# Four cross-attention blocks with LSTM, mixtures of experts and quantised output

A Trainium2 kernel in Tile, and a series of changes to it. Each change is traced through the code, then its result is given.

The kernel keeps all tokens in `xtok` and updates them layer by layer, first with an LSTM and its experts, then in a tail of three more attention layers, two of them with experts. In the tail, Python generators emit work in pieces, and `weave` interleaves an expert generator (`picked` or `moe`) with the attention and normalisation pieces of other batches. Pools give each tag a fixed number of slots: three each for the streamed `up` and `down` weights, three for `xT`, four for gathered `rows`, and eight PSUM banks split over `up`, `down`, `side` and `acc`. Data dependencies and slot releases are tracked automatically, and `Ordered` additionally holds the tail's tensor-engine instructions to program order, so the order in which `weave` emits pieces is the order of their matmuls.

## The inputs

The reference program's inputs, by name, type and shape:

~~~text
x: float32 [4, 512, 256]
ctx_1024: float32 [4, 64, 256]
mask_BxS_ff1: float32 [4, 512]
mask_BxS2_ik0: int32 [4, 64]
g_xattn: float32 [4]
g_ffn: float32 [4]
L0_xattn_Wf: float32 [256, 256]
L0_xattn_Wh: float32 [256, 256]
L0_xattn_b_att: float32 [256]
L0_xattn_v: float32 [256]
L0_xattn_W_ih0: float32 [1024, 512]
L0_xattn_W_hh0: float32 [1024, 256]
L0_xattn_b_ih0: float32 [1024]
L0_xattn_b_hh0: float32 [1024]
L0_xattn_W_ih1: float32 [1024, 256]
L0_xattn_W_hh1: float32 [1024, 256]
L0_xattn_b_ih1: float32 [1024]
L0_xattn_b_hh1: float32 [1024]
L0_ffn_w1: float32 [8, 256, 1024]
L0_ffn_b1: float32 [8, 1024]
L0_ffn_w2: float32 [8, 1024, 256]
L0_ffn_b2: float32 [8, 256]
L0_ffn_wr: float32 [256, 8]
L0_ffn_br: float32 [8]
L1_xattn_Wq_c: float32 [256, 256]
L1_xattn_bq_c: float32 [256]
L1_xattn_Wk_s: float32 [256, 256]
L1_xattn_bk_s: float32 [256]
L1_xattn_Wv_s: float32 [256, 256]
L1_xattn_bv_s: float32 [256]
L1_xattn_Wq_s: float32 [256, 256]
L1_xattn_bq_s: float32 [256]
L1_xattn_Wk_c: float32 [256, 256]
L1_xattn_bk_c: float32 [256]
L1_xattn_Wv_c: float32 [256, 256]
L1_xattn_bv_c: float32 [256]
L1_xattn_Wg: float32 [256, 512]
L1_xattn_bg: float32 [256]
L1_ffn_router_w: float32 [256, 8]
L1_ffn_w1: float32 [8, 256, 512]
L1_ffn_w3: float32 [8, 256, 512]
L1_ffn_w2: float32 [8, 512, 256]
L2_xattn_Ws: float32 [256, 256]
L2_xattn_W: float32 [256, 256]
L2_xattn_w: float32 [256, 1]
L2_xattn_b: float32 [1, 256]
L2_xattn_Wcw: float32 [1, 256]
L2_xattn_bcw: float32 [1]
L2_xattn_Wcb: float32 [1, 256]
L2_xattn_bcb: float32 [1]
L2_ffn_Wr: float32 [256, 8]
L2_ffn_br: float32 [8]
L2_ffn_W1: float32 [8, 256, 1024]
L2_ffn_b1: float32 [8, 1024]
L2_ffn_W2: float32 [8, 1024, 256]
L2_ffn_b2: float32 [8, 256]
L3_xattn_Wq: float32 [1024, 256]
L3_xattn_Wk: float32 [1024, 256]
L3_xattn_Wv: float32 [1024, 256]
L3_xattn_Wo: float32 [256, 1024]
L3_xattn_bo: float32 [256]
L3_ffn_rhs: float32 [256, 256]
~~~

## The kernel

This version passes the check below. Parts that the changes do not touch are left out, as marked.

~~~python
from collections import deque
from contextlib import ExitStack
import numpy as np
import concourse.bass as bass
import concourse.tile as tile
from concourse import bass_isa, mybir
from concourse._compat import with_exitstack
from concourse.bass import ds, ts
from concourse.masks import make_identity
FP = mybir.dt.float32
BF = mybir.dt.bfloat16
I32 = mybir.dt.int32
AF = mybir.ActivationFunctionType
ALU = mybir.AluOpType
AX = mybir.AxisListType
PSUM = bass.MemoryType.PSUM
P = 128
NB, S, D = 4, 512, 256
SC = 64
NT = NB * S
NJ = NT // P
TPB = S // P
TB = 64
NBLK = S // TB
KD = D // P
NE = 8
SLOT_A, SLOT_B, SLOT_C = 1, 2, 2
ROUND = 1.5 * 2.0**23
F_MOE = (1024, 512, 1024)
class Net:
    def __init__(self, ctx, tc, a):
        self.tc, self.nc, self.a = tc, tc.nc, a
        nc = self.nc
        keep = ctx.enter_context(tc.tile_pool(name="keep", bufs=1))
        self.keep = keep
        self.xtok = keep.tile([P, NJ, D], FP, name="xtok")
        xv = a["x"].rearrange("(j p) d -> p j d", p=P)
        for b in range(NB):
            nc.sync.dma_start(self.xtok[:, ts(b, TPB), :], xv[:, ts(b, TPB), :])
        self.ident = keep.tile([P, P], FP, name="ident")
        make_identity(nc, self.ident)
        self.eps = keep.tile([P, 1], FP, name="eps")
        nc.vector.memset(self.eps, 1e-5)
        graw = keep.tile([P, 2, 4], FP, name="graw")
        nc.sync.dma_start(graw[:, 0, :], a["g_xattn"].partition_broadcast(P))
        nc.sync.dma_start(graw[:, 1, :], a["g_ffn"].partition_broadcast(P))
        self.gate = keep.tile([P, 2, 4], FP, name="gate")
        nc.scalar.activation(self.gate, graw, AF.Tanh)
        self.before = keep.tile([P, NE, NE], FP, name="before")
        nc.gpsimd.memset(self.before, 1.0)
        nc.gpsimd.affine_select(
            out=self.before, in_=self.before, compare_op=ALU.is_gt, fill=0.0, base=0,
            pattern=[[1, NE], [-1, NE]], channel_multiplier=0,
        )
        self.weights = ctx.enter_context(tc.tile_pool(name="weights", bufs=3))
        self.ready = {part: deque() for part in ("up", "down")}
        self.coming = {part: deque() for part in ("up", "down")}
        self.expect(0, NBLK)
    def expect(self, layer, times):
        for part in self.coming.values():
            part.extend((layer, e) for _ in range(times) for e in range(NE))
    def context(self):
        nc = self.nc
        self.ctxT = self.keep.tile([P, KD, NB * SC], FP, name="ctxT")
        with self.tc.tile_pool(name="ctxp", bufs=1) as pool, self.tc.tile_pool(
            name="ctxps", bufs=2, space=PSUM
        ) as psp:
            c = pool.tile([P, 2, D], FP, name="c")
            nc.sync.dma_start(c, self.a["ctx"].rearrange("(h p) d -> p h d", p=P))
            for k in range(KD):
                ps = psp.tile([P, 2, P], FP, name="ps")
# ... lines 72 to 74 left out
    def fetch(self, part=None):
        nc, a = self.nc, self.a
        for part in (part,) if part else ("up", "down"):
            if not self.coming[part]:
                continue
            layer, e = self.coming[part].popleft()
            if part == "down":
                w = self.weights.tile([P, F_MOE[layer] // P, D], FP, name=f"down_{layer}_{e}", tag="down")
                nc.sync.dma_start(w, a[f"L{layer}_w2"][e])
            else:
                w = self.weights.tile([P, 2048], FP, name=f"up_{layer}_{e}", tag="up")
                w = w.rearrange("p (k f) -> p k f", k=KD)
                nc.sync.dma_start(w, a[f"L{layer}_w1"][e])
            self.ready[part].append((layer, e, w))
    def take(self, part, layer, e):
        got = self.ready[part].popleft()
        assert got[:2] == (layer, e)
        return got[2]
def mm(nc, out, pairs):
    pairs = list(pairs)
    for i, (l, r) in enumerate(pairs):
        nc.tensor.matmul(out, lhsT=l, rhs=r, start=i == 0, stop=i == len(pairs) - 1)
def bc(ap, axis, n):
    ap = ap.unsqueeze(axis)
    shape = list(ap.shape)
    shape[axis] = n
    return ap.to_broadcast(shape)
class Later:
    ENGINES = ("PE", "ACT", "DVE", "POOL", "SP")
    KINDS = ("soon", "chain", "bulk", "down")
    LAG = {"PE": 0, "ACT": 1, "DVE": 1, "POOL": 2, "SP": 4}
    BUFFERS = {"up": 2, "down": 2, "xn": 2, "g2": 1, "h": 2, "block": 2}
    def __init__(self, net):
        self.net = net
        self.queues = {e: {k: deque() for k in self.KINDS} for e in self.ENGINES}
        self.step = self.place = 0
        self.lag = True
        self.taken = {k: deque(maxlen=n) for k, n in self.BUFFERS.items()}
        self.table = None
# ... lines 114 to 155 left out
    def left(self):
        return sum(len(q) for qs in self.queues.values() for q in qs.values())
# ... lines 158 to 166 left out
def lstm(net):
    tc, nc, a = net.tc, net.nc, net.a
    with ExitStack() as st:
        big = st.enter_context(tc.tile_pool(name="l_big", bufs=1))
        w = {}
        w["fw"] = fw = big.tile([P, 2, 1024], FP, name="fw")
        w["whh"] = whh = big.tile([P, 2, 1024], FP, name="whh")
        w["wh"] = wh = big.tile([P, 2, 256], FP, name="wh")
        w["wie"] = wie = big.tile([P, KD, 8, P], FP, name="wie")
        w["w1"] = w1 = big.tile([P, 2, 8, P], FP, name="w1")
        w["b1"] = b1 = big.tile([P, 8], FP, name="b1")
        w["fproj"] = fproj = big.tile([P, 2, 2, 2, SC], FP, name="fproj")
        w["vrep"] = vrep = big.tile([P, 2, 32], FP, name="vrep")
        w["own"] = own = big.tile([P, 2, NB], FP, name="own")
        w["h0"] = h0 = big.tile([P, 2, NB], FP, name="h0")
        w["mv"] = mv = big.tile([P, NJ, 2], FP, name="mv")
        w["rstd"] = rstd = big.tile([P, NJ], FP, name="rstd")
        w["gate"] = big.tile([P, 1], FP, name="hgate")
        w["spare"] = big.tile([P, 2], FP, name="spare")
        with tc.tile_pool(name="l_set", bufs=1) as pool, tc.tile_pool(
            name="l_setps", bufs=2, space=PSUM
        ) as psp:
            wia = pool.tile([P, KD, 1024], FP, name="wia")
            wf = pool.tile([P, KD, 2, P], FP, name="wf")
            w1b = pool.tile([P, 2, 8, P], FP, name="w1b")
            small = pool.tile([P, 36], FP, name="small")
            bsum = pool.tile([P, 8], FP, name="bsum")
            ones = pool.tile([P, P], FP, name="ones")
            diag = pool.tile([P, 8, P], FP, name="diag")
# ... lines 196 to 239 left out
            for c in range(2):
                ps = psp.tile([P, 512], FP, name="ps")
# ... lines 242 to 246 left out
            for pr in range(2):
                for q in range(4):
                    ps = psp.tile([P, 256], FP, name="ps")
# ... lines 250 to 253 left out
            stats = pool.tile([P, NJ, 6], FP, name="ln_stats")
# ... lines 255 to 259 left out
        ctx = dict(
            one=st.enter_context(tc.tile_pool(name="l_one", bufs=1)),
            two=st.enter_context(tc.tile_pool(name="l_two", bufs=2)),
            step=st.enter_context(tc.tile_pool(name="l_step", bufs=2)),
            ps=st.enter_context(tc.tile_pool(name="l_ps", bufs=1, space=PSUM)),
            up=st.enter_context(tc.tile_pool(name="l_up", bufs=2, space=PSUM)),
            down=st.enter_context(tc.tile_pool(name="l_down", bufs=2, space=PSUM)),
        )
        recurrence(net, w, ctx)
def recurrence(net, w, pools):
# ... lines 270 to 273 left out
    ps = {
        "a": psp.tile([P, 64], FP, name="psa"),
        "f": psp.tile([P, 256], FP, name="psf"),
        "r": [psp.tile([P, SC], FP, name=f"psr{p}") for p in range(2)],
# ... lines 278 to 280 left out
    ga = [one.tile([P, 6, 2, NB], FP, name=f"ga{i}") for i in range(2)]
# ... lines 282 to 289 left out
    for t in range(S):
# ... lines 291 to 294 left out
        if v == 0:
            n = t // TB
            assert n < 3 or all(x["at"] for x in used[n - 3])
            hb = two.tile([P, 2, TB, NB], FP, name="hb", bufs=3)
            cb = two.tile([P, 2, TB, NB], FP, name="cb", bufs=3)
# ... lines 300 to 306 left out
def norm_x(net, later, w, pools, xb, i):
    nc = net.nc
    dst = xb[i] = pools["two"].tile([P, KD, NB, P], FP, name="xb")
    w.setdefault("_xb", {})
    for b in range(NB):
        j = b * TPB + i
        box = {}
        def normal(j=j, box=box):
            box["xn"] = pools["two"].tile([P, D], FP, name="xn")
# ... lines 316 to 319 left out
        def turn(box=box):
            box["ps"] = pools["up"].tile([P, KD, P], FP, name="ps_xt", tag="up")
            for k in range(KD):
                yield nc.tensor.transpose(box["ps"][:, k, :], box["xn"][:, ts(k, P)], net.ident)
        def out(b=b, box=box):
            yield nc.scalar.copy(dst[:, :, b, :], box["ps"])
# ... lines 326 to 328 left out
def gates_of_block(net, later, w, pools, xb, ge, n):
    nc = net.nc
    i, off = n // 4, 32 * (n % 4)
    for half in range(2):
        box = {}
        head = last = None
        for q in range(2):
            for k in range(KD):
                def part(q=q, k=k, half=half, box=box):
                    if not box:
                        box["ps"] = pools["up"].tile([P, 2, 256], FP, name="ps_ge", tag="up")
# ... lines 340 to 349 left out
        def out(half=half, box=box):
            if half == 0:
                ge[n] = pools["two"].tile([P, 1024], FP, name="ge")
# ... lines 353 to 363 left out
def load_moe0(net, pool):
    nc, a = net.nc, net.a
    m = {}
    m["wr"] = pool.tile([P, KD, NE], FP, name="m0_wr")
    nc.sync.dma_start(m["wr"], a["L0_wr"])
    m["br"] = pool.tile([P, NE], FP, name="m0_br")
    nc.sync.dma_start(m["br"], a["L0_br"].partition_broadcast(P))
    m["b1"] = pool.tile([P, NE, 8], FP, name="m0_b1")
    nc.sync.dma_start(m["b1"], a["L0_b1"])
    m["b2"] = pool.tile([NE, D], FP, name="m0_b2")
    nc.sync.dma_start(m["b2"], a["L0_b2"])
    return m
def block_tasks(net, later, w, m, pools, n, hb, cb):
# ... lines 377 to 380 left out
    def chain(*a, **k):
        return later.add(*a, kind="chain", **k)
    def load():
        box["xh"] = two.tile([P, 2, D], FP, name="xh")
# ... lines 385 to 390 left out
    for gp in range(4):
        cell = {}
        head = last = None
        for gc in (2 * gp, 2 * gp + 1):
            for c in range(2):
                def part(gc=gc, c=c, cell=cell):
                    if not cell:
                        cell["ps"] = up.tile([P, 2, 256], FP, name="ps_c", tag="up")
# ... lines 399 to 404 left out
        def act(gp=gp, cell=cell):
            if gp == 0:
                box["g"] = one.tile([P, 8, 256], FP, name="g2")
# ... lines 408 to 422 left out
    def act():
        g = box["g"]
        yield nc.scalar.activation(g[:, 4:6], g[:, 0:2], AF.Tanh, scale=0.25)
# ... lines 426 to 437 left out
    for p in range(2):
        cell = {}
        def turn(p=p, cell=cell):
            cell["ps"] = up.tile([P, 2, P], FP, name="ps_ht", tag="up")
            for c in range(2):
                yield nc.tensor.transpose(
                    cell["ps"][:, c, :], box["g"][:, c, ts(p, P)], net.ident
                )
# ... lines 446 to 451 left out
        def total(p=p):
            if p == 0:
                box["st"] = two.tile([P, 2, 6], FP, name="st")
                box["mv"] = two.tile([P, 2, 2], FP, name="mv2")
# ... lines 456 to 461 left out
    def root():
        box["rs"] = two.tile([P, 2], FP, name="rs")
        later.table = "sqrt"
        yield nc.scalar.activation(box["rs"], box["mv"][:, :, 1], AF.Sqrt, bias=net.eps)
# ... lines 466 to 468 left out
    for p in range(2):
        cell = {}
        def normal(p=p, cell=cell):
            cell["xn"] = two.tile([P, D], FP, name="xn")
# ... lines 473 to 476 left out
        def turn(cell=cell):
            cell["ps"] = up.tile([P, KD, P], FP, name="ps_xt", tag="up")
            for k in range(KD):
                yield nc.tensor.transpose(cell["ps"][:, k, :], cell["xn"][:, ts(k, P)], net.ident)
        def out(p=p, cell=cell):
            if p == 0:
                box["x"] = two.tile([P, KD, 256], FP, name="xm")
            yield nc.scalar.copy(box["x"][:, :, ts(p, P)], cell["ps"])
# ... lines 485 to 487 left out
    def logits():
        box["pr"] = up.tile([P, 2, NE], FP, name="ps_route", tag="up")
# ... lines 490 to 496 left out
    def tile(name, *shape):
        box[name] = two.tile([P, *shape], FP, name=f"r_{name}")
        return box[name]
# ... lines 500 to 522 left out
    def turn():
        box["pc"] = up.tile([NE, 2, P], FP, name="ps_ct", tag="up")
        for p in range(2):
            yield nc.tensor.transpose(box["pc"][:, p, :], box["comb"][:, p, :], net.ident)
    def out():
        box["cT"] = two.tile([NE, 256], FP, name="cT")
        yield nc.scalar.copy(box["cT"], box["pc"].rearrange("p b t -> p (b t)"))
# ... lines 530 to 532 left out
    for p in range(2):
        cell = {}
        def prod(p=p, cell=cell):
            cell["ps"] = down.tile([P, D], FP, name="ps_b2", tag="down")
# ... lines 537 to 539 left out
        def put(p=p, cell=cell):
            xj = box["xh"][:, p, :]
            yield nc.vector.tensor_add(xj, xj, cell["ps"])
        q = chain("PE", prod, [t], takes=["down"])
        chain("DVE", put, [q], frees=[("down", q)])
    def first(e, ex):
        gs = []
        for fp in range(4):
            cell = {}
            def part(f, k, cell=cell):
                if "w" not in ex:
                    ex["w"] = net.take("up", 0, e)
                if not cell:
                    cell["ps"] = up.tile([P, 2, 256], FP, name="ps_up", tag="up")
# ... lines 554 to 557 left out
            def act(fp=fp, cell=cell):
                if fp == 0:
                    ex["h"] = two.tile([P, 8, 256], FP, name="h", tag="h")
# ... lines 561 to 571 left out
    def second(e, ex):
        gs = []
        for p in range(2):
            cell = {}
            def part(f, p=p, cell=cell):
                if "down" not in ex:
                    ex["down"] = net.take("down", 0, e)
                if not cell:
                    cell["ps"] = down.tile([P, D], FP, name="ps_down", tag="down")
                yield nc.tensor.matmul(
                    cell["ps"], lhsT=ex["h"][:, f, ts(p, P)], rhs=ex["down"][:, f, :],
                    start=f == 0, stop=f == 7,
                )
            def put(p=p, cell=cell):
                xj = box["xh"][:, p, :]
                yield nc.vector.scalar_tensor_tensor(
                    xj, cell["ps"], box["comb"][:, p, e : e + 1], xj, ALU.mult, ALU.add
                )
            gs.append(([lambda f=f, part=part: part(f) for f in range(8)], put))
        return gs
# ... lines 592 to 630 left out
def lstm_step(net, sp, ps, w, later, ge, t, h, hnew, cnew, ga, ganext):
# ... lines 632 to 641 left out
    hw = sp.tile([P, 2, 32], FP, name="hw")
# ... lines 643 to 650 left out
    e = sp.tile([P, 2, 2, 2, SC], FP, name="e")
# ... lines 652 to 666 left out
    stat = sp.tile([P, 2, 3], FP, name="stat")
    al = sp.tile([P, 2, SC], FP, name="al")
    alT = sp.tile([P, 2, 32], FP, name="alT")
    alb = sp.tile([P, 2, NB], FP, name="alb")
# ... lines 671 to 690 left out
    gt = sp.tile([P, 8, 32], FP, name="gt")
# ... lines 692 to 697 left out
    u = sp.tile([P, 2, 2, NB], FP, name="u")
# ... lines 699 to 703 left out
    tcn = sp.tile([P, 2, NB], FP, name="tcn")
# ... lines 705 to 712 left out
def weave(main, side, ratio):
    due = 0.0
    for _ in main:
        due += ratio
        while due >= 1:
            due -= 1
            next(side, None)
    for _ in side:
        pass
def run(pieces):
    for _ in pieces:
        pass
def chain(*gens):
    for g in gens:
        yield from g
class InOrder:
    def __init__(self, tc, engine):
        self.tc, self.engine = tc, engine
    def __getattr__(self, name):
        fn = getattr(self.engine, name)
        return lambda *a, **k: self.tc.keep_in_program_order(fn(*a, **k))
class Ordered:
    def __init__(self, tc):
        self.nc, self.tensor = tc.nc, InOrder(tc, tc.nc.tensor)
    def __getattr__(self, name):
        return getattr(self.nc, name)
class Tail:
    def __init__(self, net, ctx):
        tc = net.tc
        self.net, self.nc = net, Ordered(tc)
        self.norm_pool = ctx.enter_context(tc.tile_pool(name="t_norm", bufs=2))
        self.moe_pool = ctx.enter_context(tc.tile_pool(name="t_moe", bufs=2))
        self.up = ctx.enter_context(tc.tile_pool(name="t_up", bufs=3, space=PSUM))
        self.down = ctx.enter_context(tc.tile_pool(name="t_down", bufs=2, space=PSUM))
        self.side = ctx.enter_context(tc.tile_pool(name="t_side", bufs=2, space=PSUM))
        self.acc = ctx.enter_context(tc.tile_pool(name="t_acc", bufs=1, space=PSUM))
    def ps(self, *shape):
        return self.side.tile(list(shape), FP, name="ps_side", tag="side")
def norm(t, b, out, turned=True):
    net, pool = t.net, t.norm_pool
    nc = t.nc
    stats = pool.tile([P, TPB, 6], FP, name="ln_stats")
    mv = pool.tile([P, TPB, 2], FP, name="ln_mv")
# ... lines 756 to 758 left out
    rstd = pool.tile([P, TPB], FP, name="ln_rstd")
# ... lines 760 to 762 left out
    xn = out["xn"] = pool.tile([P, TPB, D], FP, name="xn")
# ... lines 764 to 769 left out
    if turned:
        xT = out["xT"] = pool.tile([P, KD, S], FP, name="xT", bufs=3)
        for k in range(KD):
            ps = t.ps(P, TPB, P)
            for i in range(TPB):
                nc.tensor.transpose(ps[:, i, :], xn[:, i, ts(k, P)], net.ident)
            src = ps.rearrange("p i t -> p (i t)")
            if k:
                nc.scalar.copy(xT[:, k, :], src)
            else:
                nc.vector.tensor_copy(xT[:, k, :], src)
            yield
def load_router(net, layer, pool):
    nc, a = net.nc, net.a
    m = {"wr": pool.tile([P, KD, NE], FP, name=f"wr{layer}")}
    nc.sync.dma_start(m["wr"], a[f"L{layer}_wr"])
    if layer == 2:
        for n, shape in (("br", [P, NE]), ("b1", [P, NE, F_MOE[2] // P]), ("b2", [NE, D])):
            m[n] = pool.tile(shape, FP, name=f"m2_{n}")
# ... lines 789 to 791 left out
def ranked(t, layer, m, xT, rank, key):
# ... lines 793 to 795 left out
    for i in range(TPB):
        mm(nc, ps[:, i, :], ((xT[:, k, ts(i, P)], m["wr"][:, k, :]) for k in range(KD)))
    lg = pool.tile([P, TPB, NE], FP, name="lg")
    if layer == 1:
# ... lines 800 to 803 left out
    mx = pool.tile([P, TPB], FP, name="mx")
    nc.vector.tensor_reduce(mx, lg, AX.X, ALU.max)
    nc.vector.tensor_sub(key, lg, bc(mx, 2, NE))
    nc.scalar.activation(key, key, AF.Exp)
    yield
    if layer == 2:
        den = pool.tile([P, TPB], FP, name="den")
# ... lines 811 to 814 left out
    over = pool.tile([P, TPB, NE, NE], FP, name="over", bufs=1)
    same = pool.tile([P, TPB, NE, NE], FP, name="same", bufs=1)
# ... lines 817 to 822 left out
def ready_moe(t, m, b, out):
# ... lines 824 to 826 left out
    pr = pool.tile([P, TPB, NE], FP, name="pr")
    rank = pool.tile([P, TPB, NE], FP, name="rank")
# ... lines 829 to 831 left out
    comb = out["comb"] = pool.tile([P, TPB, NE], FP, name="comb")
# ... lines 833 to 844 left out
    combT = pool.tile([NE, S], FP, name="combT", bufs=1)
# ... lines 846 to 854 left out
def moe(t, m, b, got):
    net = t.net
    nc = t.nc
    nfc = F_MOE[2] // P
    for e in range(NE):
        up, down = net.take("up", 2, e), net.take("down", 2, e)
        h = t.hidden.tile([P, nfc, S], FP, name="h2")
        for f in range(nfc):
            ps = t.up.tile([P, S], FP, name="ps_up", tag="up")
            mm(nc, ps, ((up[:, k, ts(f, P)], got["xT"][:, k, :]) for k in range(KD)))
            nc.scalar.activation(h[:, f, :], ps, AF.Relu, bias=m["b1"][:, e, f : f + 1])
            yield
        net.fetch("up")
        for i in range(TPB):
            j = b * TPB + i
            ps = t.down.tile([P, D], FP, name="ps_down", tag="down")
            mm(nc, ps, ((h[:, f, ts(i, P)], down[:, f, :]) for f in range(nfc)))
            nc.vector.scalar_tensor_tensor(
                net.xtok[:, j, :], ps, got["comb"][:, i, e : e + 1], net.xtok[:, j, :],
                ALU.mult, ALU.add,
            )
            yield
        net.fetch("down")
GB = 2
GJ = GB * TPB
NP1 = 2 * GJ + NE - 1
class Picks:
    def __init__(self, t, m, pool):
        net, nc = t.net, t.nc
        self.m, self.pool = m, pool
        self.dram = pool["dram"]
        one = pool["one"]
        ones = one.tile([P, P], FP, name="ones")
        nc.vector.memset(ones, 1.0)
        self.ones, self.upper = ones, one.tile([P, P], FP, name="upper")
        nc.gpsimd.memset(self.upper, 1.0)
        nc.gpsimd.affine_select(
            out=self.upper, in_=self.upper, compare_op=ALU.is_gt, fill=0.0, base=0,
            pattern=[[1, P]], channel_multiplier=-1,
        )
        ps = t.ps(P, P)
        mm(nc, ps, [(ones, self.upper)])
        self.col = one.tile([P, P], FP, name="col")
        nc.vector.tensor_copy(self.col, ps)
        ps = t.ps(P, GJ)
        mm(nc, ps, [(self.upper, ones[:, 0:GJ])])
        self.tok = one.tile([P, GJ], FP, name="tok")
        nc.vector.scalar_tensor_tensor(self.tok, self.col[:, 0:GJ], 128.0, ps, ALU.mult, ALU.add)
def picks(t, pk, g, batches, out):
    net, pool, nc = t.net, t.moe_pool, t.nc
    two = pk.pool["two"]
    rank = two.tile([P, GJ, NE], FP, name="g_rank")
    key = two.tile([P, GJ, NE], FP, name="g_key")
    rows = out["rows"] = pk.dram.tile([GB * S, D], FP, name="rows")
    for n, b in enumerate(batches):
        got = {}
        yield from batches[b]()
        yield from norm(t, b, got)
        nc.sync.dma_start(rows[ts(n, S), :].rearrange("(i p) d -> p i d", p=P), got["xn"])
        here = ts(n, TPB)
        for _ in ranked(t, 1, pk.m, got["xT"], rank[:, here, :], key[:, here, :]):
            yield
    v = nc.vector
    def tile(name, *shape, dt=FP):
        x = out[name] = two.tile([P, *shape], dt, name=f"g_{name}")
        return x
    sel = tile("sel", GJ, NE)
    v.tensor_single_scalar(sel, rank, 1.5, ALU.is_lt)
    ps = t.ps(P, 2, GJ, NE)
    mm(nc, ps[:, 0], [(pk.upper, sel)])
    mm(nc, ps[:, 1], [(pk.ones, sel)])
    tot, pos = tile("tot", GJ + 1, NE), tile("pos", GJ, NE)
    v.memset(tot[:, 0, :], 0.0)
# ... lines 928 to 932 left out
    v.tensor_mul(both, sel, key)
    v.tensor_reduce(den, both, AX.X, ALU.add)
    v.reciprocal(den, den)
    v.tensor_scalar(den, den, net.gate[:, 1, 1:2], 0.5, ALU.mult, ALU.mult)
    v.tensor_mul(both, both, bc(den, 2, NE))
    v.scalar_tensor_tensor(first, rank, 0.5, both, ALU.is_lt, ALU.mult)
    v.tensor_sub(both, both, first)
    v.tensor_reduce(cw[:, 0, :], first, AX.X, ALU.add)
    v.tensor_reduce(cw[:, 1, :], both, AX.X, ALU.add)
    yield
    for j in range(1, GJ + 1):
        v.tensor_add(tot[:, j, :], tot[:, j, :], tot[:, j - 1, :])
    nb, start, upto = tile("nb", NE), tile("start", NE), tile("upto", NE, NE)
    v.tensor_scalar(nb, tot[:, GJ, :], 1.0 / 128, 63.5 / 128, ALU.mult, ALU.add)
    v.tensor_scalar(nb, nb, ROUND, ROUND, ALU.add, ALU.subtract)
    v.tensor_mul(upto, net.before, bc(nb, 1, NE))
    v.tensor_reduce(start, upto, AX.X, ALU.add)
    past, eb = tile("past", NP1, NE - 1), tile("eb", NP1)
    v.tensor_tensor(past, bc(start[:, 1:], 1, NP1), bc(pk.col[:, 0:NP1], 2, NE - 1), ALU.is_le)
    v.tensor_reduce(eb, past, AX.X, ALU.add)
    v.tensor_copy(tile("expert", NP1, dt=I32), eb)
    yield
    v.tensor_add(pos, pos, tot[:, 0:GJ, :])
# ... lines 956 to 960 left out
    place = tile("place", 2, GJ)
    v.tensor_reduce(place[:, 0, :], first, AX.X, ALU.add)
    v.tensor_reduce(place[:, 1, :], pos, AX.X, ALU.add)
    v.tensor_copy(tile("index", 2, GJ, dt=I32), place)
    blk = tile("blk", 2, GJ)
    v.tensor_scalar(blk, place, 1.0 / 128, -63.5 / 128, ALU.mult, ALU.add)
    v.tensor_scalar(blk, blk, ROUND, ROUND, ALU.add, ALU.subtract)
    v.scalar_tensor_tensor(place, blk, -128.0, place, ALU.mult, ALU.add)
    yield
    ps = t.ps(P, NP1)
    for k in range(2):
        for j in range(GJ):
            hot = two.tile([P, P], FP, name="hot")
            v.tensor_scalar(hot, pk.col, place[:, k, j : j + 1], None, ALU.is_equal)
            val = two.tile([P, NP1], FP, name="val")
            v.tensor_scalar(
                val, pk.col[:, 0:NP1], blk[:, k, j : j + 1], pk.tok[:, j : j + 1],
                ALU.is_equal, ALU.mult,
            )
            nc.tensor.matmul(
                ps, lhsT=hot, rhs=val, start=k == j == 0, stop=k == 1 and j == GJ - 1
            )
            if j % 4 == 3:
                yield
    v.tensor_copy(tile("token", NP1, dt=I32), ps)
    yield
def picked(t, pk, got):
    net, nc = t.net, t.nc
    sp, two = net.nc.sync, pk.pool["two"]
    three = pk.pool["three"]
    res = got["res"] = pk.dram.tile([NP1 * P, D], FP, name="res")
    w, x, h = {}, {}, {}
    def fetch(i):
        if i >= NP1:
            return
        up = net.weights.tile([P, 2, KD, 512], FP, name="up_1", tag="up")
        down = net.weights.tile([P, 4, D], FP, name="down_1", tag="down")
        e = sp.value_load(got["expert"][0:1, i : i + 1], min_val=0, max_val=NE - 1)
        for dst, n in ((up[:, 0], "w1"), (up[:, 1], "w3"), (down, "w2")):
            sp.dma_start(dst, net.a[f"L1_{n}"][ds(e, 1)].rearrange("e p k f -> p (e k) f"))
        w[i] = up, down
    def gather(i):
        if i >= NP1:
            return
        xg = three.tile([P, D], FP, name="xg", tag="rows")
        nc.gpsimd.indirect_dma_start(
            out=xg[:, :], out_offset=None, in_=got["rows"][:, :],
            in_offset=bass.IndirectOffsetOnAxis(ap=got["token"][:, i : i + 1], axis=0),
        )
        x[i] = xg
    def turn(i):
        ps = t.ps(P, KD, P)
        for k in range(KD):
            nc.tensor.transpose(ps[:, k, :], x[i][:, ts(k, P)], net.ident)
        xT = x[i] = two.tile([P, KD, P], FP, name="xT_1")
        nc.vector.tensor_copy(xT, ps)
    for i in range(3):
        fetch(i)
        gather(i)
    yield
    turn(0)
    yield
    for i in range(NP1 + 2):
        if i < NP1:
            up = w[i][0]
            ps = [t.up.tile([P, 512], FP, name="ps_up", tag="up") for _ in range(2)]
            for n in range(2):
                mm(nc, ps[n], ((x[i][:, k, :], up[:, n, k, :]) for k in range(KD)))
            h[i] = two.tile([P, 512], FP, name="h_1")
            nc.scalar.activation(h[i], ps[0], AF.Tanh, scale=0.5)
            nc.vector.scalar_tensor_tensor(h[i], h[i], 1.0, ps[0], ALU.add, ALU.mult)
            nc.vector.tensor_mul(h[i], h[i], ps[1])
            yield
        if i and i <= NP1:
            ps = t.ps(P, 4, P)
            for f in range(4):
                nc.tensor.transpose(ps[:, f, :], h[i - 1][:, ts(f, P)], net.ident)
            h[i - 1] = two.tile([P, 4, P], FP, name="hT_1")
            nc.scalar.copy(h[i - 1], ps)
            yield
        if i > 1:
            ps = t.down.tile([P, D], FP, name="ps_down", tag="down")
            mm(nc, ps, ((h[i - 2][:, f, :], w[i - 2][1][:, f, :]) for f in range(4)))
            y = two.tile([P, D], FP, name="y_1")
            nc.vector.tensor_copy(y, ps)
            nc.sync.dma_start(res[ts(i - 2, P), :], y)
            yield
        if i + 1 < NP1:
            turn(i + 1)
            yield
        fetch(i + 3)
        gather(i + 3)
def back(t, pk, g, got):
    net, nc = t.net, t.nc
    for j in range(GJ):
        for k in range(2):
            y = pk.pool["three"].tile([P, D], FP, name="yg", tag="rows")
            nc.gpsimd.indirect_dma_start(
                out=y[:, :], out_offset=None, in_=got["res"][:, :],
                in_offset=bass.IndirectOffsetOnAxis(ap=got["index"][:, k, j : j + 1], axis=0),
            )
            xj = net.xtok[:, g * GJ + j, :]
            nc.vector.scalar_tensor_tensor(
                xj, y, got["cw"][:, k, j : j + 1], xj, ALU.mult, ALU.add
            )
        yield
def load_l1(net, pool):
    nc, a = net.nc, net.a
    w = {}
    for n in ("wqc", "wks", "wvs", "wqs", "wkc", "wvc"):
        w[n] = pool.tile([P, KD, D], FP, name=f"l1_{n}")
        nc.sync.dma_start(w[n], a[f"L1_{n}"])
    w["wg"] = pool.tile([P, 2 * KD, D], FP, name="l1_wg")
    nc.sync.dma_start(w["wg"], a["L1_wg"])
    w["b"] = pool.tile([P, 7, 2], FP, name="l1_b")
    nc.sync.dma_start(w["b"], a["L1_b"])
    w["interp"] = pool.tile([SC, S], FP, name="l1_interp")
    nc.sync.dma_start(w["interp"], a["interp"])
    return w
BIAS = {n: i for i, n in enumerate(("qc", "ks", "vs", "qs", "kc", "vc", "g"))}
def context_l1(t, w, pool):
    net = t.net
    nc = t.nc
    w["hbg"] = pool.tile([P, 2], FP, name="hbg")
    nc.vector.tensor_scalar_mul(w["hbg"], w["b"][:, 6, :], 0.5)
    for n in ("ks", "qs"):
        w[f"{n}T"] = pool.tile([P, 2, NB * SC], FP, name=f"{n}T")
# ... lines 1088 to 1091 left out
    w["vs"] = pool.tile([SC, NB, D], FP, name="vs")
# ... lines 1093 to 1096 left out
def both_ways(t, w, pool, b):
    net = t.net
    nc = t.nc
    def b_of(n, oc):
        return w["b"][:, BIAS[n], oc : oc + 1]
# ... lines 1102 to 1104 left out
    qcT = pool.tile([P, 2, S], FP, name="qcT", tag="qo")
    kcT = pool.tile([P, 2, S], FP, name="kcT")
# ... lines 1107 to 1112 left out
    vc = pool.tile([P, TPB, D], FP, name="vc")
# ... lines 1114 to 1126 left out
    m1 = pool.tile([P, TPB], FP, name="m1")
    nc.vector.tensor_reduce(m1, ps, AX.X, ALU.max)
    a1 = pool.tile([P, TPB, SC], FP, name="a1")
# ... lines 1130 to 1134 left out
    m2 = pool.tile([SC, 3], FP, name="m2")
    nc.vector.tensor_reduce(m2[:, 0:1], ps, AX.X, ALU.max)
    nc.vector.tensor_scalar_mul(m2[:, 0:1], m2[:, 0:1], -1.0 / 16)
    a2 = pool.tile([SC, S], FP, name="a2")
# ... lines 1139 to 1149 left out
    a1T = pool.tile([SC, S], FP, name="a1T")
# ... lines 1151 to 1155 left out
    a2T = pool.tile([P, TPB, SC], FP, name="a2T")
# ... lines 1157 to 1160 left out
    s2c = pool.tile([SC, D], FP, name="s2c")
    nc.vector.tensor_copy(s2c, ps)
    yield
    mix = pool.tile([P, 4, S], FP, name="mix")
# ... lines 1165 to 1172 left out
    out = pool.tile([P, 2, S], FP, name="out", tag="qo")
# ... lines 1174 to 1197 left out
def load_l2(net, pool):
    nc, a = net.nc, net.a
    w = {}
    for n in ("ws", "w"):
        w[n] = pool.tile([P, KD, D], FP, name=f"l2_{n}", tag="rt" if n == "ws" else "l2_w")
        nc.sync.dma_start(w[n], a[f"L2_{n}"])
    w["vec"] = pool.tile([P, 4, KD], FP, name="l2_vec")
    nc.sync.dma_start(w["vec"], a["L2_vec"])
    w["bc"] = pool.tile([P, 2], FP, name="l2_bc")
    nc.sync.dma_start(w["bc"][:, 0:1], a["L2_bcw"].partition_broadcast(P))
    nc.sync.dma_start(w["bc"][:, 1:2], a["L2_bcb"].partition_broadcast(P))
    w["mask"] = pool.tile([P, NB * SC], I32, name="l2_mask")
    nc.sync.dma_start(w["mask"], a["mask"].partition_broadcast(P))
    return w
def context_l2(t, w, pool):
    net = t.net
    nc = t.nc
    w["wslide"] = pool.tile([P, KD, 63], FP, name="wslide")
    nc.vector.memset(w["wslide"], 0.0)
    nc.vector.tensor_copy(w["wslide"][:, :, 31], w["vec"][:, 0, :])
    w["txtT"] = pool.tile([P, KD, NB * SC], FP, name="txtT")
# ... lines 1219 to 1223 left out
    w["cw"] = pool.tile([P, 2, NB * SC], FP, name="cw")
    rep = pool.tile([P, 2, KD, P], FP, name="rep")
# ... lines 1226 to 1231 left out
    w["off"] = pool.tile([P, NB, SC], FP, name="off")
# ... lines 1233 to 1237 left out
def additive(t, w, pool, b):
# ... lines 1239 to 1242 left out
    featT = pool.tile([P, KD, S], FP, name="featT", tag="fy")
# ... lines 1244 to 1248 left out
    psr = t.acc.tile([P, S], FP, name="psr", tag="psr")
    groups = [(i, ec) for i in range(16) for ec in range(KD)]
    before = None
    for i, ec in [*groups, (None, None)]:
        hs = []
        for q in range(4) if i is not None else ():
            col = b * SC + 16 * q + i
            h = pool.tile([P, S], FP, name="h", bufs=8)
# ... lines 1257 to 1271 left out
    rt = pool.tile([P, S], FP, name="rt", tag="rt")
# ... lines 1273 to 1277 left out
    rho = pool.tile([P, TPB, SC], FP, name="rho")
# ... lines 1279 to 1285 left out
    mx = pool.tile([P, TPB], FP, name="mx")
# ... lines 1287 to 1292 left out
    wb = pool.tile([P, 2, TPB], FP, name="wb")
    prod = pool.tile([P, TPB, SC], FP, name="prod")
# ... lines 1295 to 1302 left out
    y = pool.tile([P, TPB, D], FP, name="y", tag="fy")
# ... lines 1304 to 1313 left out
NP = 8
def load_l3(net, pool):
    nc, a = net.nc, net.a
    w = {}
    w["wq"] = pool.tile([P, KD, 1024], FP, name="l3_wq")
    wkv = pool.tile([P, 2, KD, 1024], FP, name="l3_wkv", tag="atT")
# ... lines 1320 to 1322 left out
    w["wo"] = pool.tile([P, NP, D], FP, name="l3_wo")
    nc.sync.dma_start(w["wo"], a["L3_wo"])
    w["bo"] = pool.tile([1, D], FP, name="l3_bo")
    nc.sync.dma_start(w["bo"], a["L3_bo"])
    w["rhs"] = pool.tile([P, KD, D], FP, name="l3_rhs", tag="at", bufs=2)
    nc.sync.dma_start(w["rhs"], a["L3_rhs"])
    return w
def context_l3(t, w, pool):
    net = t.net
    nc = t.nc
    w["ones"] = pool.tile([1, P], FP, name="ones")
    nc.vector.memset(w["ones"], 1.0)
    w["kT"] = pool.tile([P, NP, NB * SC], FP, name="kT")
    w["v"] = pool.tile([P, NB, NP, 64], FP, name="v")
    for pr in range(NP):
        ps = t.ps(P, NB * SC)
        mm(nc, ps, ((w["wk"][:, k, ts(pr, P)], net.ctxT[:, k, :]) for k in range(KD)))
        nc.vector.tensor_copy(w["kT"][:, pr, :], ps)
        yield
    for b in range(NB):
        ps = t.ps(P, 512)
        for par in range(2):
            mm(nc, ps[ts(par, 64), :], (
                (net.ctxT[:, k, ts(b, SC)], w["wv"][:, k, ts(par, 512)]) for k in range(KD)
            ))
        nc.scalar.copy(w["v"][:, b].rearrange("p n d -> p (n d)"), ps)
        yield
    w["identb"] = pool.tile([P, P], BF, name="identb")
    nc.vector.tensor_copy(w["identb"], net.ident)
    ab = pool.tile([P, KD, D], FP, name="ab", tag="at", bufs=2)
    rsc = w["rsc"] = pool.tile([P, D], FP, name="rsc")
    for k in range(KD):
        nc.vector.scalar_tensor_tensor(
            ab[:, k, :], w["rhs"][:, k, :], -1.0, w["rhs"][:, k, :], ALU.mult, ALU.max
        )
    nc.vector.tensor_max(ab[:, 0, :], ab[:, 0, :], ab[:, 1, :])
    nc.gpsimd.partition_all_reduce(rsc, ab[:, 0, :], P, bass_isa.ReduceOp.max)
    yield
    nc.vector.tensor_scalar(rsc, rsc, 1e-12, 1.0 / 127.0, ALU.max, ALU.mult)
    rinv = pool.tile([P, D], FP, name="rinv")
    nc.vector.reciprocal(rinv, rsc)
    w["qr"] = pool.tile([P, KD, D], BF, name="qr")
    for k in range(KD):
        nc.vector.tensor_mul(ab[:, k, :], w["rhs"][:, k, :], rinv)
        nc.vector.tensor_scalar(ab[:, k, :], ab[:, k, :], ROUND, ROUND, ALU.add, ALU.subtract)
        nc.vector.tensor_scalar(w["qr"][:, k, :], ab[:, k, :], 127.0, -127.0, ALU.min, ALU.max)
    yield
def heads(t, w, pool, b):
    net = t.net
    nc = t.nc
    got = {}
    yield from norm(t, b, got)
    qT = pool.tile([P, NP, S], FP, name="qT", tag="qo")
    for pr in range(NP):
        ps = t.ps(P, S)
        mm(nc, ps, ((w["wq"][:, k, ts(pr, P)], got["xT"][:, k, :]) for k in range(KD)))
        nc.scalar.copy(qT[:, pr, :], ps)
        yield
    atT = pool.tile([P, NP, S], FP, name="atT", tag="atT")
    for i in range(TPB):
        at = pool.tile([P, NP, 2, SC], FP, name="at", tag="at", bufs=2)
        ev = at.rearrange("p n o s -> p o n s")
        m = pool.tile([P, 2, NP], FP, name="m", bufs=2)
        for par in range(2):
            ps = t.ps(P, NP, SC)
            r = ts(par, 64)
            for pr in range(NP):
                mm(nc, ps[:, pr, :], [(qT[r, pr, ts(i, P)], w["kT"][r, pr, ts(b, SC)])])
            nc.vector.tensor_reduce(m[:, par, :], ps, AX.X, ALU.max)
            nc.vector.tensor_sub(ev[:, par], ps, bc(m[:, par, :], 2, SC))
            yield
        nc.scalar.activation(at, at, AF.Exp, scale=0.125)
        sm = pool.tile([P, NP, 2], FP, name="sm", bufs=2)
        nc.vector.tensor_reduce(sm, at, AX.X, ALU.add)
        nc.vector.reciprocal(sm, sm)
        nc.vector.tensor_mul(at, at, bc(sm, 3, SC))
        yield
        for half in range(2):
            pt = t.ps(P, 4, P)
            for n in range(4):
                nc.tensor.transpose(
                    pt[:, n, :], at[:, half * 4 + n].rearrange("p o s -> p (o s)"), net.ident
                )
            nc.scalar.copy(atT[:, ts(half, 4), ts(i, P)], pt)
            yield
    oT = pool.tile([P, NP, S], FP, name="oT", tag="qo")
    for pr in range(NP):
        ps = t.ps(P, S)
        for par in range(2):
            r = ts(par, 64)
            mm(nc, ps[r, :], [(w["v"][r, b, pr, :], atT[r, pr, :])])
        if pr % 2:
            nc.scalar.copy(oT[:, pr, :], ps)
        else:
            nc.vector.tensor_copy(oT[:, pr, :], ps)
        yield
    for i in range(TPB):
        ps = t.ps(P, D)
        mm(nc, ps, [(oT[:, pr, ts(i, P)], w["wo"][:, pr, :]) for pr in range(NP)] + [
            (w["ones"], w["bo"])
        ])
        xj = net.xtok[:, b * TPB + i, :]
        nc.vector.scalar_tensor_tensor(xj, ps, net.gate[:, 0, 3:4], xj, ALU.mult, ALU.add)
        yield
def quantised(t, w, pool, b, out):
    net = t.net
    nc = t.nc
    got = {}
    yield from norm(t, b, got, turned=False)
    xn = got["xn"]
    lsc = pool.tile([P, TPB], FP, name="lsc")
    linv = pool.tile([P, TPB], FP, name="linv")
    nc.vector.tensor_reduce(lsc, xn, AX.X, ALU.max, apply_absolute_value=True)
    nc.vector.tensor_scalar(lsc, lsc, 1e-12, 1.0 / 127.0, ALU.max, ALU.mult)
    nc.vector.reciprocal(linv, lsc)
    yield
    ov = out.rearrange("(j p) d -> p j d", p=P)
    for i in range(TPB):
        j = b * TPB + i
        y = pool.tile([P, D], FP, name="yq", bufs=2)
        nc.vector.tensor_scalar(y, xn[:, i, :], linv[:, i : i + 1], ROUND, ALU.mult, ALU.add)
        nc.vector.tensor_scalar(y, y, ROUND, 127.0, ALU.subtract, ALU.min)
        ql = pool.tile([P, D], BF, name="ql", bufs=2)
        nc.vector.tensor_scalar_max(ql, y, -127.0)
        pt = t.side.tile([P, KD, P], BF, name="pt", tag="side")
        for k in range(KD):
            nc.tensor.transpose(pt[:, k, :], ql[:, ts(k, P)], w["identb"])
        qT = pool.tile([P, KD, P], BF, name="qqT", bufs=3)
        nc.scalar.copy(qT, pt)
        ps = t.ps(P, D)
        mm(nc, ps, ((qT[:, k, :], w["qr"][:, k, :]) for k in range(KD)))
        nc.vector.scalar_tensor_tensor(y, ps, lsc[:, i : i + 1], w["rsc"], ALU.mult, ALU.mult)
        nc.vector.scalar_tensor_tensor(
            y, y, net.gate[:, 1, 3:4], net.xtok[:, j, :], ALU.mult, ALU.add
        )
        nc.sync.dma_start(ov[:, j, :], y)
        yield
@with_exitstack
def gated_blocks_kernel(ctx: ExitStack, tc: tile.TileContext, a, out):
# ... lines 1462 to 1465 left out
    mp = ctx.enter_context(tc.tile_pool(name="routers", bufs=1))
    got = [{} for _ in range(NB)]
    pairs = [{} for _ in range(2)]
    def second(b):
        return ready_moe(t, m2, b, got[b])
    with tc.tile_pool(name="attn2", bufs=1, side="right") as p2, ExitStack() as st:
        pool = {
            n: st.enter_context(tc.tile_pool(name=f"picks_{n}", bufs=k, side="right"))
            for n, k in (("one", 1), ("two", 2), ("three", 4))
        }
        pool["dram"] = st.enter_context(
            tc.tile_pool(name="picks_dram", bufs=2, space=bass.MemoryType.DRAM)
        )
        with tc.tile_pool(name="attn1", bufs=1) as p1:
            w1 = load_l1(net, p1)
            m1, m2 = load_router(net, 1, mp), load_router(net, 2, mp)
            w2 = load_l2(net, p2)
            context_l1(t, w1, p1)
            pk = Picks(t, m1, pool)
            def layer1(g):
                return picks(t, pk, g, {
                    b: lambda b=b: both_ways(t, w1, p1, b) for b in (2 * g, 2 * g + 1)
                }, pairs[g])
            run(layer1(0))
            weave(picked(t, pk, pairs[0]), chain(layer1(1), context_l2(t, w2, p2)), 1.0)
        t.hidden = ctx.enter_context(tc.tile_pool(name="t_hidden", bufs=2))
        weave(
            picked(t, pk, pairs[1]),
            chain(back(t, pk, 0, pairs[0]), additive(t, w2, p2, 0), second(0), additive(t, w2, p2, 1)), 2.0,
        )
        net.expect(2, NB)
        for _ in range(3):
            net.fetch()
        weave(moe(t, m2, 0, got[0]), chain(back(t, pk, 1, pairs[1]), additive(t, w2, p2, 2), second(1)), 1.0)
        weave(moe(t, m2, 1, got[1]), chain(additive(t, w2, p2, 3), second(2)), 1.0)
    p3 = ctx.enter_context(tc.tile_pool(name="attn3", bufs=1))
    w3 = load_l3(net, p3)
    def layer3(b):
        return chain(heads(t, w3, p3, b), quantised(t, w3, p3, b, out))
    weave(
        moe(t, m2, 2, got[2]),
        chain(second(3), context_l3(t, w3, p3), layer3(0), layer3(1)), 1.35,
    )
    weave(moe(t, m2, 3, got[3]), layer3(2), 0.6)
    run(layer3(3))
def _rows(m):
    m = np.asarray(m)
    k, n = m.shape[-2:]
    m = m.reshape(*m.shape[:-2], k // P, P, n)
    return np.ascontiguousarray(np.swapaxes(m, -3, -2))
def _col(v):
    return np.ascontiguousarray(np.asarray(v).reshape(2, P).T)
def _unit(v):
    v = np.asarray(v).reshape(-1, 4, 2, 32)
    return np.ascontiguousarray(v.transpose(1, 3, 0, 2).reshape(P, -1))
def _interpolation():
    pos = (np.arange(S, dtype=np.float32) + np.float32(0.5)) * np.float32(SC / S) - np.float32(0.5)
    pos = np.clip(pos, 0.0, SC - 1).astype(np.float32)
    lo = np.floor(pos).astype(np.int32)
    hi = np.minimum(lo + 1, SC - 1)
    w = pos - lo.astype(np.float32)
    m = np.zeros((SC, S), np.float32)
    np.add.at(m, (lo, np.arange(S)), np.float32(1) - w)
    np.add.at(m, (hi, np.arange(S)), w)
    return m
def _layout(i):
# ... lines 1532 to 1583 left out
def kernel(**inputs):
# ... lines 1585 to 1589 left out
    for name, v in _layout(inputs).items():
        arrays[f"in_{name}_dram"] = v
        args[name] = nc.dram_tensor(
            f"in_{name}_dram", v.shape, mybir.dt.from_np(v.dtype), kind="ExternalInput"
        ).ap()
    out = nc.dram_tensor("out_0_dram", (NT, D), FP, kind="ExternalOutput").ap()
# ... lines 1596 to 1600 left out
~~~

## The check

Each version is built for the chip and then run in the instruction-level simulator with its race detector on. The run must end, and the outputs must be finite and agree with the reference within bounds. A version can fail by a data race (a PSUM bank conflict among them), a semaphore race, a deadlock, NaN or inf, wrong values, a read of memory that it has not written, or a refusal by the build. The simulator fills memory that was never written with NaN and refuses most reads of bytes that still belong to an earlier tile. Tile gives a tile its slot at its first write; tiles of one tag take their slots in the order in which the code first writes them, while other ready work may be reordered; a deadlock over slots is found when the kernel is built.

## Change 1, to the kernel above

~~~diff
--- before.py
+++ after.py
@@ -1380,7 +1380,7 @@
         yield
     atT = pool.tile([P, NP, S], FP, name="atT", tag="atT")
     for i in range(TPB):
-        at = pool.tile([P, NP, 2, SC], FP, name="at", tag="at", bufs=2)
+        at = pool.tile([P, NP, 2, SC], FP, name="at", bufs=2)
         ev = at.rearrange("p n o s -> p o n s")
         m = pool.tile([P, 2, NP], FP, name="m", bufs=2)
         for par in range(2):
@@ -1471,7 +1471,7 @@
     with tc.tile_pool(name="attn2", bufs=1, side="right") as p2, ExitStack() as st:
         pool = {
             n: st.enter_context(tc.tile_pool(name=f"picks_{n}", bufs=k, side="right"))
-            for n, k in (("one", 1), ("two", 2), ("three", 4))
+            for n, k in (("one", 1), ("two", 2), ("three", 3))
         }
         pool["dram"] = st.enter_context(
             tc.tile_pool(name="picks_dram", bufs=2, space=bass.MemoryType.DRAM)
@@ -1491,7 +1491,7 @@
         t.hidden = ctx.enter_context(tc.tile_pool(name="t_hidden", bufs=2))
         weave(
             picked(t, pk, pairs[1]),
-            chain(back(t, pk, 0, pairs[0]), additive(t, w2, p2, 0), second(0), additive(t, w2, p2, 1)), 2.0,
+            chain(back(t, pk, 0, pairs[0]), additive(t, w2, p2, 0), second(0), additive(t, w2, p2, 1)), 2.5,
         )
         net.expect(2, NB)
         for _ in range(3):
@@ -1504,7 +1504,7 @@
         return chain(heads(t, w3, p3, b), quantised(t, w3, p3, b, out))
     weave(
         moe(t, m2, 2, got[2]),
-        chain(second(3), context_l3(t, w3, p3), layer3(0), layer3(1)), 1.35,
+        chain(second(3), context_l3(t, w3, p3), layer3(0), layer3(1)), 1.2,
     )
     weave(moe(t, m2, 3, got[3]), layer3(2), 0.6)
     run(layer3(3))
~~~

The change drops the explicit `tag="at"` from the `at` tile in `heads`, cuts the `picks_three` pool from four buffers to three, and alters two `weave` ratios. Two things are to be checked: whether three `rows` slots serve `xg` and `yg` in their woven write order without a circular wait, and whether `attn3` fits in SBUF with the slots `at` takes under its default tag.

`picked` gathers `xg` 0, 1 and 2 before its first yield and fills the three `rows` slots. At 2.5 the weave then runs `back` for `j` 0 and 1, so four `yg` stand before `turn(0)`; the other 12 also precede `gather(3)`. The first `yg` waits for `xg` 0, read only by the two transposes of `turn(0)`. `back` issues no tensor instruction, so it puts nothing in front of them in program order. Each `yg` is freed by the `scalar_tensor_tensor` behind its gather. Later, `gather(i + 3)` follows `turn(i + 1)`, which leaves one unread `xg`. No wait is circular.

Without `tag=` the tag is the name, here again `at`. `l3_rhs`, `ab` and `at` therefore still share two slots of 8 × 2 × 64 × 4 = 4096 bytes. `attn3` asks for the bytes it asked for before, and `picks_three` is closed when it opens. `l3_rhs` and `ab` have their last readers in `context_l3`, which `chain` drains before `heads`, so the slots come free; and as `attn3` asks for the same bytes as before, the pool fits.

Verdict: it passes the check.

Result: the version passed the check.

## Change 2, to the kernel above

~~~diff
--- before.py
+++ after.py
@@ -878,6 +878,7 @@
 GB = 2
 GJ = GB * TPB
 NP1 = 2 * GJ + NE - 1
+NS1 = 20
 class Picks:
     def __init__(self, t, m, pool):
         net, nc = t.net, t.nc
@@ -947,6 +948,8 @@
     v.tensor_scalar(nb, nb, ROUND, ROUND, ALU.add, ALU.subtract)
     v.tensor_mul(upto, net.before, bc(nb, 1, NE))
     v.tensor_reduce(start, upto, AX.X, ALU.add)
+    v.tensor_reduce(tile("nall", 1), nb, AX.X, ALU.add)
+    v.tensor_copy(tile("blocks", 1, dt=I32), out["nall"])
     past, eb = tile("past", NP1, NE - 1), tile("eb", NP1)
     v.tensor_tensor(past, bc(start[:, 1:], 1, NP1), bc(pk.col[:, 0:NP1], 2, NE - 1), ALU.is_le)
     v.tensor_reduce(eb, past, AX.X, ALU.add)
@@ -990,6 +993,7 @@
     three = pk.pool["three"]
     res = got["res"] = pk.dram.tile([NP1 * P, D], FP, name="res")
     w, x, h = {}, {}, {}
+    sp.dma_start(res[NS1 * P :, :], net.a["x"][0 : (NP1 - NS1) * P, :])
     def fetch(i):
         if i >= NP1:
             return
@@ -1014,42 +1018,50 @@
             nc.tensor.transpose(ps[:, k, :], x[i][:, ts(k, P)], net.ident)
         xT = x[i] = two.tile([P, KD, P], FP, name="xT_1")
         nc.vector.tensor_copy(xT, ps)
-    for i in range(3):
-        fetch(i)
-        gather(i)
-    yield
-    turn(0)
-    yield
-    for i in range(NP1 + 2):
-        if i < NP1:
-            up = w[i][0]
-            ps = [t.up.tile([P, 512], FP, name="ps_up", tag="up") for _ in range(2)]
-            for n in range(2):
-                mm(nc, ps[n], ((x[i][:, k, :], up[:, n, k, :]) for k in range(KD)))
-            h[i] = two.tile([P, 512], FP, name="h_1")
-            nc.scalar.activation(h[i], ps[0], AF.Tanh, scale=0.5)
-            nc.vector.scalar_tensor_tensor(h[i], h[i], 1.0, ps[0], ALU.add, ALU.mult)
-            nc.vector.tensor_mul(h[i], h[i], ps[1])
-            yield
-        if i and i <= NP1:
-            ps = t.ps(P, 4, P)
-            for f in range(4):
-                nc.tensor.transpose(ps[:, f, :], h[i - 1][:, ts(f, P)], net.ident)
-            h[i - 1] = two.tile([P, 4, P], FP, name="hT_1")
-            nc.scalar.copy(h[i - 1], ps)
-            yield
-        if i > 1:
-            ps = t.down.tile([P, D], FP, name="ps_down", tag="down")
-            mm(nc, ps, ((h[i - 2][:, f, :], w[i - 2][1][:, f, :]) for f in range(4)))
-            y = two.tile([P, D], FP, name="y_1")
-            nc.vector.tensor_copy(y, ps)
-            nc.sync.dma_start(res[ts(i - 2, P), :], y)
-            yield
-        if i + 1 < NP1:
-            turn(i + 1)
-            yield
-        fetch(i + 3)
-        gather(i + 3)
+    def blocks(lo, hi):
+        def ask(i):
+            if i < hi:
+                fetch(i)
+                gather(i)
+        for i in range(lo, lo + 3):
+            ask(i)
+        yield
+        turn(lo)
+        yield
+        for i in range(lo, hi + 2):
+            if i < hi:
+                up = w[i][0]
+                ps = [t.up.tile([P, 512], FP, name="ps_up", tag="up") for _ in range(2)]
+                for n in range(2):
+                    mm(nc, ps[n], ((x[i][:, k, :], up[:, n, k, :]) for k in range(KD)))
+                h[i] = two.tile([P, 512], FP, name="h_1")
+                nc.scalar.activation(h[i], ps[0], AF.Tanh, scale=0.5)
+                nc.vector.scalar_tensor_tensor(h[i], h[i], 1.0, ps[0], ALU.add, ALU.mult)
+                nc.vector.tensor_mul(h[i], h[i], ps[1])
+                yield
+            if lo < i <= hi:
+                ps = t.ps(P, 4, P)
+                for f in range(4):
+                    nc.tensor.transpose(ps[:, f, :], h[i - 1][:, ts(f, P)], net.ident)
+                h[i - 1] = two.tile([P, 4, P], FP, name="hT_1")
+                nc.scalar.copy(h[i - 1], ps)
+                yield
+            if i > lo + 1:
+                ps = t.down.tile([P, D], FP, name="ps_down", tag="down")
+                mm(nc, ps, ((h[i - 2][:, f, :], w[i - 2][1][:, f, :]) for f in range(4)))
+                y = two.tile([P, D], FP, name="y_1")
+                nc.vector.tensor_copy(y, ps)
+                nc.sync.dma_start(res[ts(i - 2, P), :], y)
+                yield
+            if i + 1 < hi:
+                turn(i + 1)
+                yield
+            ask(i + 3)
+    yield from blocks(0, NS1)
+    n = nc.values_load(got["blocks"][0:1, 0:1], min_val=0, max_val=NP1)
+    with net.tc.If(n > NS1):
+        run(blocks(NS1, NP1))
+    yield
 def back(t, pk, g, got):
     net, nc = t.net, t.nc
     for j in range(GJ):
~~~

The change runs the first `NS1` blocks of `picked` always and the rest under `tc.If` on a loaded block count, prefilling the tail of `res` from `x`. Two things are to be checked: whether the `If` body's `up`, `down`, `rows` and PSUM tiles get slots without awaiting later work, and whether every `res` row that `back` gathers holds its block's result rather than the prefill.

`ask(i)` acts only for `i < hi`, and `blocks(0, NS1)` runs to `i` = 21, so blocks 0 to 19 are read out before the `If`. Its body is drained by one `run` and holds no side piece. It asks for blocks 20, 21 and 22: three tiles for three `up`, three `down` and four `rows` slots. Two `ps_up` per block fit three PSUM slots, `ps_down` is copied to `y`, and each `t.ps` is copied out before the next. Every release that the body waits for stands before it or inside it.

`nb` rounds (`tot` + 63.5) / 128, the ceiling of a whole count. The 2048 picks over 8 experts make at most 16 + 7 = 23 blocks. An expert's places lie in its `nb` blocks from `start`, so for `n` up to 20 no index reaches row 2560, where the prefill begins. Above 20 the body writes blocks 20 to 22, after the prefill by write-after-write on `res`. `back` gathers in a later weave and reads results only.

Verdict: it passes the check.

Result: the version passed the check.

## Change 3, to the kernel above

~~~diff
--- before.py
+++ after.py
@@ -1491,7 +1491,7 @@
         t.hidden = ctx.enter_context(tc.tile_pool(name="t_hidden", bufs=2))
         weave(
             picked(t, pk, pairs[1]),
-            chain(back(t, pk, 0, pairs[0]), additive(t, w2, p2, 0), second(0), additive(t, w2, p2, 1)), 2.0,
+            chain(back(t, pk, 0, pairs[0]), additive(t, w2, p2, 0), second(0), additive(t, w2, p2, 1)), 2.5,
         )
         net.expect(2, NB)
         for _ in range(3):
@@ -1504,7 +1504,7 @@
         return chain(heads(t, w3, p3, b), quantised(t, w3, p3, b, out))
     weave(
         moe(t, m2, 2, got[2]),
-        chain(second(3), context_l3(t, w3, p3), layer3(0), layer3(1)), 1.35,
+        chain(second(3), context_l3(t, w3, p3), layer3(0), layer3(1)), 1.2,
     )
     weave(moe(t, m2, 3, got[3]), layer3(2), 0.6)
     run(layer3(3))
~~~

The change alters only two `weave` ratios, raising the one beside `picked(t, pk, pairs[1])` to 2.5 and lowering the one beside `moe(t, m2, 2, got[2])` to 1.2. Two things are to be checked: whether `xg` and `yg` can share the four `rows` slots in their new write order, and whether `xT` tiles from `second(3)` and `heads` find slots while `moe` holds its own.

The `rows` tag has four slots, and `xg` 0, 1 and 2 take three before the first yield of `picked`. At 2.5 the first four yields draw 2, 3, 2 and 3 side pieces, of which the first eight belong to `back`. All 16 `yg` are thus written before `gather(3)`. The first takes the fourth slot; its `res` comes from the previous weave, its `index` and `cw` from `run(layer1(0))`, and the `scalar_tensor_tensor` behind it frees the slot. `gather(3)` follows `turn(1)`, when only `xg` 2 is unread. The order has room.

`xT` has three slots. `got[2]["xT"]` is read by `moe(t, m2, 2, got[2])` up to expert 7, and `second(3)` writes `got[3]["xT"]` for the last weave. `got[1]["xT"]` had its last readers in the weave before. `heads` of `layer3(0)` takes the third slot, and its sixteen `qT` matmuls read it. `layer3(1)` comes behind them in the same chain and reuses that slot, while `quantised` passes `turned=False` and takes none. Ratio 1.2 moves the pieces, but each wait still points to earlier matmuls.

Verdict: it passes the check.

Result: the version passed the check.

## Change 4, on top of change 3

~~~diff
--- before.py
+++ after.py
@@ -768,7 +768,7 @@
         )
     yield
     if turned:
-        xT = out["xT"] = pool.tile([P, KD, S], FP, name="xT", bufs=3)
+        xT = out["xT"] = pool.tile([P, KD, S], FP, name="xT")
         for k in range(KD):
             ps = t.ps(P, TPB, P)
             for i in range(TPB):
~~~

The change removes `bufs=3` from the `xT` tile in `norm`, so that it takes the two buffers of the `t_norm` pool. Two things are to be checked: whether `heads` gets an `xT` slot without waiting on matmuls placed after it in tensor-engine program order, and whether the `xT` tiles of `picks` and `additive` are released before later `norm` calls need them.

`xT` now has the two slots of `t_norm`. `second(2)` fills one with `got[2]["xT"]`, which `moe(t, m2, 2, got[2])` reads for every expert up to 7. `second(3)` opens that weave and fills the other with `got[3]["xT"]`, kept for the last weave. After the 14 pieces of `context_l3`, `heads` of `layer3(0)` calls `norm` while `moe` is among its early experts. `nc.vector.tensor_copy(xT[:, k, :], src)` at `k` = 0 is the first write and finds both slots held.

The slot of `got[2]["xT"]` comes free after expert 7's up matmuls. `Ordered` keeps tensor instructions in program order, and `weave` has put the `qT` matmuls of `heads` ahead of those. The `qT` matmuls read the `xT` that has no slot, so the tensor engine stops and expert 7 is never reached. The weight fetches, three experts ahead, stall behind it.

The second place holds: `ranked` reads the tile of `picks` straight after `norm`, and `chain` drains `additive` before the next generator. The build stops on the first circle.

Verdict: it deadlocks.

Result: the version deadlocked.

~~~text
DeadlockException: Deadlock detected!
Tile up_2_5_51920 (needed by I-51921, InstDMACopy from kernel.py::87) is waiting for a slot of tag 'up' of pool 'weights' (bufs=3); all of that tag's slots are held by up_2_2_51431, up_2_3_51602, up_2_4_51747.
Tile xT_51825 (needed by I-51831, InstTensorCopy from kernel.py::780) is waiting for a slot of tag 'xT' (without tag= or offset=, a tile's tag is its name) of pool 't_norm' (bufs=2); all of that tag's slots are held by xT_51289, xT_51525.
Tile down_2_5_52003 (needed by I-52004, InstDMACopy from kernel.py::83) is waiting for a slot of tag 'down' of pool 'weights' (bufs=3); all of that tag's slots are held by down_2_2_51473, down_2_3_51668, down_2_4_51832.
If the tiles on a line above must be live at the same time, raise bufs= for their tag or give some of them another tag.
[cut]
~~~

## Change 5, to the kernel above

~~~diff
--- before.py
+++ after.py
@@ -768,7 +768,7 @@
         )
     yield
     if turned:
-        xT = out["xT"] = pool.tile([P, KD, S], FP, name="xT", bufs=3)
+        xT = out["xT"] = pool.tile([P, KD, S], FP, name="xT")
         for k in range(KD):
             ps = t.ps(P, TPB, P)
             for i in range(TPB):
~~~

The change gives the `xT` tile in `norm` the default two buffers of `t_norm` in place of three, leaving every `weave` ratio as it was. Two things are to be checked: whether `additive` and `second` never need more than two live `xT` tiles while `moe` reads one, and whether `layer3(0)` can write its `xT` while `got[2]` and `got[3]` keep theirs.

Beside `moe(t, m2, 0, got[0])`, which reads `got[0]["xT"]`, the side runs `additive(t, w2, p2, 2)` and then `second(1)`. `chain` drains the first before the second starts, so the slot of `additive` passes to `got[1]["xT"]`. Beside `moe(t, m2, 1, got[1])` the same happens with `additive(t, w2, p2, 3)` and `second(2)`. Two live tiles are the most there, and the two slots of `t_norm` suffice.

In the next weave `moe(t, m2, 2, got[2])` keeps `got[2]["xT"]` up to expert 7, and `second(3)` writes `got[3]["xT"]` for the last weave. Both slots are held. At 1.35 the 96 yields of `moe` draw at most 129 side pieces, so `layer3(0)`, behind `second(3)` and the 14 pieces of `context_l3`, starts among the early experts. Its `norm` needs a third slot at `nc.vector.tensor_copy(xT[:, k, :], src)`.

That copy waits for expert 7's up matmuls. In the program order of `Ordered` these stand behind the `qT` matmuls of `heads`, which wait for the copy. The circle is closed, and the weight fetches stall behind it.

Verdict: it deadlocks.

Result: the version deadlocked.

~~~text
DeadlockException: Deadlock detected!
Tile down_2_4_51851 (needed by I-51852, InstDMACopy from kernel.py::83) is waiting for a slot of tag 'down' of pool 'weights' (bufs=3); all of that tag's slots are held by down_2_1_51372, down_2_2_51473, down_2_3_51676.
Tile up_2_5_51961 (needed by I-51962, InstDMACopy from kernel.py::87) is waiting for a slot of tag 'up' of pool 'weights' (bufs=3); all of that tag's slots are held by up_2_2_51431, up_2_3_51606, up_2_4_51783.
Tile xT_51795 (needed by I-51801, InstTensorCopy from kernel.py::780) is waiting for a slot of tag 'xT' (without tag= or offset=, a tile's tag is its name) of pool 't_norm' (bufs=2); all of that tag's slots are held by xT_51289, xT_51525.
If the tiles on a line above must be live at the same time, raise bufs= for their tag or give some of them another tag.
[cut]
~~~
